# A change to a kernel

A Trainium2 kernel in raw Bass. Each change is traced through the code before it is run; then its result is given, and at the end why.

## The inputs

From the reference program:

~~~python
kernel_name = 'mk_prb_d1_jaxref_r8_ddfff2'
_drawn_inputs = setup_inputs
def setup_inputs(seed: int=0):
    np.random.seed(seed)
    _w = jnp.asarray
    def _L0_attn_setup():
        import jax, jax.numpy as jnp
        import numpy as np
        D_MODEL = 128
        N_HEADS = 16
        HEAD_DIM = D_MODEL // N_HEADS
        ROPE_BASE = 10000.0
        def _rope(q, k):
            S, Dh = (q.shape[1], q.shape[-1])
            inv_freq = 1.0 / ROPE_BASE ** (jnp.arange(0, Dh, 2, dtype=jnp.float32) / Dh)
            t = jnp.arange(S, dtype=jnp.float32)
            freqs = jnp.outer(t, inv_freq)
            emb = jnp.concatenate([freqs, freqs], axis=-1)
            cos = jnp.cos(emb)[None, :, None, :]
            sin = jnp.sin(emb)[None, :, None, :]
            def rotate_half(v):
                v1, v2 = (v[..., :Dh // 2], v[..., Dh // 2:])
                return jnp.concatenate([-v2, v1], axis=-1)
            return (q * cos + rotate_half(q) * sin, k * cos + rotate_half(k) * sin)
        key = jax.random.key(seed)
        ks = jax.random.split(key, 5)
        B, S = (1, 512)
        scale = 1.0 / np.sqrt(D_MODEL)
        x = jax.random.normal(ks[0], (B, S, D_MODEL), dtype=jnp.float32)
        Wq = jax.random.normal(ks[1], (D_MODEL, D_MODEL), dtype=jnp.float32) * scale
        Wk = jax.random.normal(ks[2], (D_MODEL, D_MODEL), dtype=jnp.float32) * scale
        Wv = jax.random.normal(ks[3], (D_MODEL, D_MODEL), dtype=jnp.float32) * scale
        Wo = jax.random.normal(ks[4], (D_MODEL, D_MODEL), dtype=jnp.float32) * scale
        return {'x': x, 'Wq': Wq, 'Wk': Wk, 'Wv': Wv, 'Wo': Wo}
    _L0_attn_in = _L0_attn_setup()
    def _L0_ffn_setup():
        import jax, jax.numpy as jnp
        import numpy as np
        B, N, C, F, E, K = (2, 256, 128, 512, 8, 2)
        key = jax.random.key(seed)
        k = jax.random.split(key, 6)
        xavier1 = float(np.sqrt(6.0 / (C + F)))
        xavier2 = float(np.sqrt(6.0 / (F + C)))
        return {'x': jax.random.normal(k[0], (B, N, C), dtype=jnp.float32), 'router_w': jax.random.normal(k[1], (E, C), dtype=jnp.float32) * 0.01, 'w1': jax.random.uniform(k[2], (E, F, C), dtype=jnp.float32, minval=-xavier1, maxval=xavier1), 'b1': jnp.zeros((E, F), dtype=jnp.float32), 'w2': jax.random.uniform(k[3], (E, C, F), dtype=jnp.float32, minval=-xavier2, maxval=xavier2), 'b2': jnp.zeros((E, C), dtype=jnp.float32)}
    _L0_ffn_in = _L0_ffn_setup()
    _d = {'L0_attn_x': _L0_attn_in['x'], 'L0_attn_Wq': _L0_attn_in['Wq'], 'L0_attn_Wk': _L0_attn_in['Wk'], 'L0_attn_Wv': _L0_attn_in['Wv'], 'L0_attn_Wo': _L0_attn_in['Wo'], 'L0_ffn_router_w': _L0_ffn_in['router_w'], 'L0_ffn_w1': _L0_ffn_in['w1'], 'L0_ffn_b1': _L0_ffn_in['b1'], 'L0_ffn_w2': _L0_ffn_in['w2'], 'L0_ffn_b2': _L0_ffn_in['b2']}
    _x0 = _d['L0_attn_x']
    _d['L0_attn_x'] = jax.random.normal(jax.random.fold_in(jax.random.key(seed), 1), (4, 1024, 128), dtype=_x0.dtype)
    del _x0
    return _d
def setup_inputs(seed=0):
    import zlib
    import numpy as np
    out = dict(_drawn_inputs(seed))
    spreads = {'L0_ffn_b1': (0.0, 0.1), 'L0_ffn_b2': (0.0, 0.1)}
    factors = {}
    for name, (base, spread) in spreads.items():
        noise = np.random.default_rng([zlib.crc32(name.encode()), seed]).standard_normal(out[name].shape)
        drawn = base * np.exp(spread * noise) if base else spread * noise
        out[name] = jnp.asarray(drawn.astype(out[name].dtype))
    for name, factor in factors.items():
        out[name] = (out[name] * factor).astype(out[name].dtype)
    return out
~~~

## The kernel

This version passes the check below. Parts that the changes do not touch are left out, as marked.

~~~python
from contextlib import ExitStack
import concourse.bass as bass
from concourse import mybir
F32 = mybir.dt.float32
BF16 = mybir.dt.bfloat16
F32R = mybir.dt.float32r
I32 = mybir.dt.int32
ACT = mybir.ActivationFunctionType
ALU = mybir.AluOpType
AX_X = mybir.AxisListType.X
P = 128
B, S, C = 4, 1024, 128
T = S // P
NT = B * T
H, DH = 16, 8
HG = 4
G = H // HG
UNITS = B * G
E, F = 8, 512
FC = F // P
HALF = 512
CK = HALF // P
PARTS = 2
KROWS = PARTS * PARTS * DH
KALL = KROWS + 2
HALF_P = P // 2
# ... lines 27 to 69 left out
def max_items():
    pieces = [[(0, 0, 0), (CK, 1, 1)], [(1, 0, 0), (CK + 1, 1, 1)], [(2, 0, 0)], [(CK + 2, 1, 1)], [(3, 0, 0)],
              [(CK + 3, 1, 1)]] + [[(qb, 0, 2)] for qb in range(CK, T)]
    return [(hp, subs) for subs in pieces for hp in range(PAIRS)]
def piece_width(qb, c):
    return min((qb + 1) * P - c * HALF, HALF)
def attention_steps():
    return [(c, kb, max(0, kb - 4 * c) * P) for c in range(2) for kb in range(4 * c + 4)]
def plan_items(counts, first, turn):
    steps = len(counts)
    plan, n = [[] for _ in range(steps)], 0
# ... lines 81 to 85 left out
def block_program(nc, x, w_projs, router, w_experts, b2, rope_t, consts, masks, out,
                  parts_d, zero_rows_d, heads_d, slots_in_d, slots_out_d, sums_d):
    ctx = ExitStack()
    with ctx:
        def sb(name, shape, dt=F32):
# ... lines 91 to 95 left out
        ITEMS, STEPS = max_items(), attention_steps()
        NI, NS = len(ITEMS), len(STEPS)
        MI = NI + 1
        SHARED = [HALF - q0 <= HALF // 2 for _, _, q0 in STEPS]
        BANKS = [2 if shared else HG for shared in SHARED]
        NB = sum(BANKS)
        def banks_before(u, n):
            return u * NB + sum(BANKS[:n])
# ... lines 104 to 115 left out
        k_high = sb("k_high", [P, 3 * HALF])
# ... lines 117 to 149 left out
        later_s = sb("later_s", [P, HALF], BF16)
# ... lines 151 to 155 left out
        probs = [sb(f"probs{i}", [P, HG, HALF]) for i in range(3)]
# ... lines 157 to 164 left out
        oraw = [xnT[:, i * HALF:(i + 1) * HALF] for i in range(2)]
        mx = [sb(f"mx{i}", [P, HG, 3, CK]) for i in range(2)]
# ... lines 167 to 170 left out
        hidden_scores = [q_high[:].bitcast(BF16)[:, g * HALF:(g + 1) * HALF] for g in range(4)]
# ... lines 172 to 181 left out
        bank = ctx.enter_context(nc.psum_tensor("bank", [P, 8, HALF], F32))
# ... lines 183 to 185 left out
        ms = [pair[2], pair[3]]
        names = """const_loaded w_loaded tab_loaded eps_ready table_loaded consts_ready pool_step
        ln_halves ln_stats ln_std ln_rstd xn_ready xnT_made xnT_ready
        q_made qs_made k_made ks_made q_used qs_used k_used ks_used roped ones_ready rows_zero rows_ready later_cleared later_ready
        q_first k_first q_split k_split stack_cleared zeros_stored masks_loaded v_made v_copied logits_made logits_copied """
        names += """rt_step rt_shifted rt_exped chosen_ready counted gT_made gT_kept routed
        zeros_ready slots_zeroed scattered counts_kept expert_known """
        names += """scores_made scores_read mneg_ready max_joined
        scoresT_made probs_made diag_seen diag_masked probs_used v_staged heads_copied """
        names += """experts_loaded w1_free w1_staged w2_free w2_staged xT_made xT_ready
        h_made hid_low hid_high y_made y_copied
        b2_zeroed b2_loaded combined sums_loaded sums_inverted att_ready sums_spread over_made
        proj_made out_stored"""
        s = {n: sem(n) for n in names.split()}
        parts_written = [[sem(f"{n}_parts_written{i}") for i in range(2)] for n in "qk"]
        x_loaded = [sem(f"x_loaded{b}") for b in range(B)]
        acc_loaded = [sem(f"acc_loaded{b}") for b in range(B)]
        sums_stored = [sem(f"sums_stored{b}") for b in range(B)]
        xt_loaded = [sem(f"xt_loaded{i}") for i in range(4)]
        y_stored = [sem(f"y_stored{i}") for i in range(4)]
        gathered = [sem(f"gathered{i}") for i in range(GOT)]
        late_loaded = [sem(f"late_loaded{i}") for i in range(B)]
        mrow_stored = [sem(f"mrow_stored{i}") for i in range(2)]
        stack_loaded = [sem(f"stack_loaded{i}") for i in range(4)]
        last_loaded = [sem(f"last_loaded{c}") for c in range(2)]
        heads_stored = [sem(f"heads_stored{i}") for i in range(2)]
        block = ctx.enter_context(nc.Block())
        FIRST, TURN = 8, 7
        LEAD = 2
        TILES_OF_STEP = [2, 2, 2, 1, 2, 2, 2, 0, 2, 2, 2, 1]
        plan = plan_items(TILES_OF_STEP, FIRST, TURN)
        assert sum(map(len, plan)) == NI
        AT_START = 2
        TILES_OF_STEP_0 = [2, 3, 3, 2, 3, 3, 2, 0, 0, 0, 0, 0]
        assert AT_START + sum(TILES_OF_STEP_0[:TURN]) == NI
        plan_0 = [[(1, AT_START + sum(TILES_OF_STEP_0[:j]) + i) for i in range(n)] if j < TURN else plan[j]
                  for j, n in enumerate(TILES_OF_STEP_0)]
        def plan_of(u, j):
            return (plan_0 if isinstance(u, int) and u == 0 else plan)[j]
        PREPARED = {(2, "k"): 1, (2, "ks"): 1, (2, "v"): 1, (2, "logits"): 1, (3, "q"): 1, (3, "qs"): 1, (3, "k"): 1,
                    (3, "ks"): 1, (3, "v"): 1, (3, "logits"): 2}
        def place_of(b, stage):
            return pair[(7 * b + ("turned", "q", "qs", "k", "ks", "v", None, "logits").index(stage)) % 2
                        if stage != "turned" else (7 * b - (b > 0)) % 2]
        def items_at(b, stage):
            keys = list(PREPARED)
            if (b, stage) not in PREPARED:
                return range(0)
            first = sum(PREPARED[k] for k in keys[:keys.index((b, stage))])
            return range(first, first + PREPARED[b, stage])
        WARM = [30, 35, 1, 10, 12, 6]
        HALFWAY = (LAST + 1) * MI + sum(ahead == 2 for step in plan for ahead, _ in step)
        PROJECTS = {(LAST + 3, 2): 0, (LAST + 3, 5): 1, (LAST + 3, 8): 2}
        FINISHES = {(LAST + 2, 11): 0, (LAST + 3, 2): 1, (LAST + 3, 5): 2}
        INVERTS = {8: 0, 9: 1, 10: 2}
        ACC_AT = [0, 3, TILES - 4, TILES - 2]
        SCATTERS = ([[0] * 12] * 2 + [[0, 0, 0, 1, 1, 1, 1, 1, 1, 0, 0, 1]] * 4 + [[0, 0, 0, 1, 1, 1, 1, 1, 0, 0, 0, 1]] * 5
                    + [[0, 0, 1, 1, 1, 1, 1, 1, 0, 0, 0, 0]])
        assert sum(map(sum, SCATTERS)) == 2 * NT
        TRANSFERS = [[0, 0, 0, 2, 2, 2, 2, 2, 2, 1, 1, 2], [1, 0, 0, 2, 2, 2, 2, 2, 2, 1, 1, 2],
                     [1, 0, 0, 2, 2, 2, 2, 2, 2, 1, 1, 2], [1, 1, 1, 2, 2, 2, 2, 2, 1, 0, 0, 0]]
# ... lines 247 to 255 stand in the diff
        def st_of(u, n, i):
            return st[(banks_before(u, n) + i) % 3]
        HEADS_AT = [3, NS - 1]
        def gather_order(n):
            return n // 4 * 2 + n % 2, n // 2 % 2
        @block.sync
        def _(sp):
            def load_x(b):
                sp.dma_start(x_all[:, b * T:(b + 1) * T, :],
                             x[b * S:(b + 1) * S, :].rearrange("(t p) c -> p t c", p=P)).then_inc(x_loaded[b], 16)
            load_x(0)
            sp.dma_start(const_s[:], consts).then_inc(s["const_loaded"], 16)
            sp.dma_start(masks_s, masks).then_inc(s["masks_loaded"], 16)
            sp.dma_start(w_proj[:], w_projs).then_inc(s["w_loaded"], 16)
            sp.dma_start(w_router[:], router).then_inc(s["w_loaded"], 16)
            load_x(1)
            for n in range(2):
                sp.dma_start(tabs[:, n, :], rope_t[n:n + 1, :, :].broadcast_to([H, DH, S])
                             ).then_inc(s["tab_loaded"], 16)
            for b in range(2, B):
                load_x(b)
            def keep_parts(b):
                for first, n, part, tile in (("q_first", 0, 0, high_q[b % 2]), ("k_first", 1, 0, high_k[b % 2]),
                                             ("q_split", 0, 1, rope_q[b % 2]), ("k_split", 1, 1, rope_k[b % 2])):
                    sp.wait_ge(s[first], b + 1)
                    sp.dma_start(parts_d[n, b * G:(b + 1) * G, :, part, :, :].rearrange("g h d s -> (g h) d s"), tile
                                 ).then_inc(parts_written[n][b % 2], 16)
            def load_ones(i):
                sp.wait_ge(s["stack_cleared"], i + 1)
                for g in range(2):
                    sp.dma_start(kstk[i][g][KROWS:KALL, :, :].bitcast(F32).rearrange("n h (t q) -> n (h t) q", q=P), one_rows
                                 ).then_inc(stack_loaded[i], 16)
            def zero_slots(i):
                tiles = slice(i * TILES // 4, (i + 1) * TILES // 4)
                sp.dma_start(slots_in_d.rearrange("(j p) c -> p j c", p=P)[:, tiles, :],
                             zeros.unsqueeze(1).broadcast_to([P, TILES // 4, C])).then_inc(s["slots_zeroed"], 16)
            def load_stacks(u, r):
                def rows(n, g, at, part, count):
                    src = parts_d[n, bass.ds(u, 1), :, part:part + count, :, :].rearrange(
                        "o (h g) a d s -> g (o a d) h s", g=2)[g]
                    sp.dma_start((qstk, kstk)[n][r][g][at * DH:(at + count) * DH, :, :].bitcast(F32), src
                                 ).then_inc(stack_loaded[r], 16)
                for g in range(2):
                    rows(1, g, 0, 0, 2)
                    rows(0, g, 0, 0, 2)
                    rows(0, g, 2, 0, 2)
                    rows(1, g, 2, 1, 1)
                    rows(1, g, 3, 0, 1)
                    sp.dma_start(qstk[r][g][KROWS:KALL, :, :].bitcast(F32).rearrange("n h s -> n (h s)"), zero_rows_d
                                 ).then_inc(stack_loaded[r], 16)
            def store_max_rows(u, par, halves=range(2)):
                sp.wait_ge(s["scores_read"], (u + 1) * MI)
                for g in halves:
                    for n in range(2):
                        row = KROWS + n
                        sp.dma_start(qstk[par][g][row:row + 1, :, :].bitcast(F32).rearrange(
                            "o h (t q) -> o (h t) q", q=P),
                            mrow[par % 2][(2 * g + n) * PAIRS * T:(2 * g + n + 1) * PAIRS * T, :]
                            ).then_inc(mrow_stored[par % 2], 16)
            def store_heads(u, c):
                sp.wait_ge(s["heads_copied"], 2 * u + c + 1)
                for h in range(HG):
                    sp.dma_start(heads_d[bass.ds(u, 1), h, :, c * HALF:(c + 1) * HALF].rearrange("u r q -> (u r) q"),
# ... lines 319 to 371 left out
            def load_last_sums():
                sp.wait_ge(heads_stored[0], 64 * UNITS)
                sp.wait_ge(heads_stored[1], 64 * (UNITS - 1))
                for to, c, u in ((0, 0, UNITS), (CK * H, 1, UNITS - 1)):
                    src = heads_d[LAST:u, :, DH, c * HALF:(c + 1) * HALF].rearrange("g h (k q) -> (g h) k q", q=P)
                    n = (u - LAST) * HG * CK
                    sp.dma_start(sums_s[to:to + n, B - 1, :], src).then_inc(s["sums_loaded"], 16)
            def spread_last():
                sp.wait_ge(s["sums_inverted"], B)
                for to, c, u in ((0, 0, UNITS), (CK * H, 1, UNITS - 1)):
                    n = (u - LAST) * HG
                    sp.dma_start(sums_d[B - 1, 0:n, c * HALF:(c + 1) * HALF].rearrange("h (k q) -> h k q", q=P),
                                 sums_s[to:to + n * CK, B - 1, :]).then_inc(sums_stored[B - 1], 16)
                sp.wait_ge(sums_stored[B - 1], 32)
                for c, u in ((0, UNITS), (1, UNITS - 1)):
                    n, cols = (u - LAST) * HG, slice(c * HALF, (c + 1) * HALF)
                    sp.dma_start(over_s[B - 1][0:n * DH, cols], sums_d[B - 1, 0:n, cols].unsqueeze(1).broadcast_to(
                        [n, DH, HALF])).then_inc(last_loaded[c], 16)
                    sp.dma_start(heads_s[B - 1][0:n * DH, cols], heads_d[LAST:u, :, 0:DH, cols].rearrange(
                        "g h d s -> (g h) d s")).then_inc(last_loaded[c], 16)
            def store_last(c):
                sp.wait_ge(s["scores_read"], UNITS * MI + B + c)
                sp.wait_ge(s["combined"], 2 * NT)
                t0 = (B - 1) * T + c * CK
                sp.dma_start(out[t0 * P:(t0 + CK) * P, :].rearrange("(t p) c -> p t c", p=P),
                             acc[:, t0:t0 + CK, :]).then_inc(s["out_stored"], 16)
            def store_out(b):
                sp.wait_ge(s["scores_read"], UNITS * MI + b + 1)
# ... lines 400 to 423 left out
            for b in range(B):
                keep_parts(b)
                if b == 0:
                    for written in parts_written:
                        sp.wait_ge(written[0], 16 * PARTS)
# ... lines 429 to 437 left out
            for written in parts_written:
                for i in range(2):
                    sp.wait_ge(written[i], 16 * PARTS * 2)
# ... lines 441 to 447 left out
        def _(pool):
# ... lines 449 to 451 left out
            def split(b):
                i = b % 2
                for n, (used, used2, t, r) in enumerate((("q_used", "qs_used", turned_q[i], rope_q[i]),
# ... lines 455 to 457 left out
                    pool.tensor_tensor(r, r, t, ALU.add).then_inc(s["roped"], 1)
# ... lines 459 to 484 left out
            pool.memset(later_s[:], 0.0).then_inc(s["later_cleared"], 1)
            pool.wait_ge(s["later_cleared"], 1)
            pool.affine_select(out=later_s[:, HALF - P:HALF], in_=later_s[:, HALF - P:HALF], compare_op=ALU.is_ge,
                               fill=-1e30, base=0, pattern=[[-1, P]], channel_multiplier=1
                               ).then_inc(s["later_ready"], 1)
# ... lines 490 to 514 left out
            def unit(u, r):
                for n, (c, kb, q0) in enumerate(STEPS):
# ... lines 517 to 539 left out
        def _(act):
# ... lines 541 to 558 left out
            def high(b, n):
                tile, r, first = ((high_q, rope_q, "q_first"), (high_k, rope_k, "k_first"))[n]
                if b >= 2:
                    act.wait_ge(parts_written[n][b % 2], 16 * PARTS)
# ... lines 563 to 590 left out
            def unit(u, begin=0, end=NS):
                for n in range(begin, end):
# ... lines 593 to 595 left out
                    for i in range(BANKS[n]):
                        act.wait_ge(s["scoresT_made"], banks_before(u, n) + i + 1)
                        if SHARED[n]:
                            to = probs[n % 3][:, i::2, q0:HALF]
                            src = st_of(u, n, i)[:, 0:2 * (HALF - q0)].rearrange("p (h q) -> p h q", h=2)
                        else:
                            to, src = probs[n % 3][:, i, q0:HALF], st_of(u, n, i)[:, 0:HALF - q0]
                        nc.scalar.activation(to, src, ACT.Exp, scale=SCALE).then_inc(s["probs_made"], 1)
            def tile_T(j, r):
                act.wait_ge(s["xT_made"], j + 1)
                nc.scalar.copy(xtT[r % 2], ms[r % 2][:, 2 * P:3 * P]).then_inc(s["xT_ready"], 1)
# ... lines 607 to 614 left out
            def tile(j, r):
# ... lines 616 to 621 left out
                for f in range(FC // 2):
                    nc.scalar.activation(hid[r % 2][:, f * P:(f + 1) * P], ms[r % 2][:, f * P:(f + 1) * P], ACT.Relu,
# ... lines 624 to 631 left out
                all_tiles(act, tile)
            for written in parts_written:
                act.wait_ge(written[1], 16 * PARTS * 2)
            act.wait_ge(stack_loaded[0], 32 + 12 * 16)
            act.wait_ge(s["scores_read"], MI)
            for n in range(2):
                act.dma_start(qstk[0][1][KROWS + n:KROWS + n + 1, :, :].bitcast(F32).rearrange(
                    "o h (t q) -> o (h t) q", q=P), mrow[0][(2 + n) * PAIRS * T:(3 + n) * PAIRS * T, :]
                    ).then_inc(mrow_stored[0], 16)
            unit(0)
            for u in range(1, LAST):
                unit(u)
            unit(LAST, 0, LEAD)
            experts()
            unit(LAST, LEAD)
            for u in range(LAST + 1, UNITS):
                unit(u)
        @block.vector
        def _(dve):
            v = nc.vector
            def row_stats(b):
                dve.wait_ge(x_loaded[b], 16)
                for t in range(b * T, (b + 1) * T):
                    last = v.bn_stats(halves[:, t, :], x_all[:, t, :])
                last.then_inc(s["ln_halves"], 1)
                dve.wait_ge(s["ln_halves"], b + 1)
                for t in range(b * T, (b + 1) * T):
                    last = v.bn_aggr(mean_var[:, t, :], halves[:, t, :])
                last.then_inc(s["ln_stats"], 1)
            def normalise(b):
                dve.wait_ge(s["ln_std"], b + 1)
                cols = slice(b * T, (b + 1) * T)
                v.reciprocal(rstd[:, cols], std[:, cols]).then_inc(s["ln_rstd"], 1)
                dve.wait_ge(s["ln_rstd"], b + 1)
                for t in range(b * T, (b + 1) * T):
                    last = v.tensor_scalar(xn_all[:, t, :], x_all[:, t, :], mean_var[:, t, 0:1], rstd[:, t:t + 1],
                                           ALU.subtract, ALU.mult)
                last.then_inc(s["xn_ready"], 1)
            def cosine(b, made, used, ps, t, n):
                dve.wait_ge(s[made], b + 1)
                if b >= 2:
                    dve.wait_ge(s["roped"], 2 * (b - 2) + n)
                v.tensor_tensor(t[b % 2], ps, cos_s, ALU.mult).then_inc(s[used], 1)
            def sine(b, made, used, written, ps, r):
                dve.wait_ge(s[made], b + 1)
                if b >= 2:
                    dve.wait_ge(written[b % 2], 16 * PARTS)
                v.tensor_tensor(r[b % 2], ps, sin_s, ALU.mult).then_inc(s[used], 1)
            def cos_q(b):
                cosine(b, "q_made", "q_used", place_of(b, "q"), turned_q, 1)
            def sin_q(b):
                sine(b, "qs_made", "qs_used", parts_written[0], place_of(b, "qs"), rope_q)
            def cos_k(b):
                cosine(b, "k_made", "k_used", place_of(b, "k"), turned_k, 2)
            def sin_k(b):
                sine(b, "ks_made", "ks_used", parts_written[1], place_of(b, "ks"), rope_k)
            def read_item(u, r, n):
                hp, subs = ITEMS[n]
                qb, c, a = subs[0]
# ... lines 691 to 704 stand in the diff
                to = mx[r % 2][:, 2 * hp:2 * hp + 2, a:a + len(subs), qb % CK]
                v.tensor_reduce(to, src.rearrange("p g (a k) -> p g a k", k=w), AX_X, ALU.max, negate=True
                                ).then_inc(s["scores_read"], 1)
            def early_items(b, stage):
                for n in items_at(b, stage):
                    read_item(0, 0, n)
            row_stats(0)
            normalise(0)
            row_stats(1)
            normalise(1)
            dve.wait_ge(s["tab_loaded"], 16 * 2)
            cos_q(0)
            sin_q(0)
            row_stats(2)
            cos_k(0)
            sin_k(0)
            normalise(2)
            row_stats(3)
            for b in range(1, B):
                cos_q(b)
                early_items(b, "q")
                sin_q(b)
                early_items(b, "qs")
                if b == 1:
                    normalise(3)
                cos_k(b)
                early_items(b, "k")
                sin_k(b)
                early_items(b, "ks")
                early_items(b, "v")
                early_items(b, "logits")
            k = Steps(dve, s["rt_step"])
            def wide(t):
                return t.unsqueeze(2).broadcast_to([P, NT, E])
            def step(ins):
                k.done(ins)
                k.settle()
            em = em8.unsqueeze(1).broadcast_to([P, NT, E])
            m0, m1, one1, one2 = rt
            dve.wait_ge(s["logits_copied"], B)
            dve.wait_ge(s["const_loaded"], 16)
            dve.wait_ge(s["xn_ready"], B)
            step(v.reduce_max(r_s[:, 0, :], logits[:], AX_X))
            v.tensor_tensor(m0, logits[:], wide(r_s[:, 0, :]), ALU.subtract).then_inc(s["rt_shifted"], 1)
            dve.wait_ge(s["rt_exped"], 1)
            step(v.reduce_sum(r_s[:, 1, :], m1, AX_X))
            step(v.reciprocal(r_s[:, 0, :], r_s[:, 1, :]))
            step(v.tensor_tensor(m1, m1, wide(r_s[:, 0, :]), ALU.mult))
            for n, one in enumerate((one1, one2)):
                step(v.reduce_max(share[:, n, :], m1, AX_X))
                step(v.tensor_tensor(m0, m1, wide(share[:, n, :]), ALU.is_equal))
                step(v.tensor_tensor(m0, m0, em, ALU.mult))
                step(v.tensor_reduce(r_s[:, 1, :], m0, AX_X, ALU.min))
                step(v.tensor_tensor(one, em, wide(r_s[:, 1, :]), ALU.is_equal))
                if n == 0:
                    step(v.scalar_tensor_tensor(m1, one, -2.0, m1, ALU.mult, ALU.add))
            flat = "p t e -> p (t e)"
            v.tensor_tensor(chosen_b, one1.rearrange(flat), one2.rearrange(flat), ALU.add
                            ).then_inc(s["chosen_ready"], 1)
            dve.wait_ge(s["consts_ready"], 1)
            def split_max(u, r):
                dve.wait_ge(s["scores_read"], u * MI + NI)
                m = mx[r % 2]
# ... lines 768 to 771 left out
                for g in range(2):
                    last = v.tensor_copy(neg[:, 0, g, :, :].bitcast(F32R), least[:, g, :, :])
                last.then_inc(s["mneg_ready"], 1)
                dve.wait_ge(s["mneg_ready"], 2 * u + 1)
                for g in range(2):
                    last = v.tensor_tensor(neg[:, 1, g, :, :].bitcast(F32R), least[:, g, :, :], neg[:, 0, g, :, :],
                                           ALU.subtract)
                last.then_inc(s["mneg_ready"], 1)
            def copy_rows(u, r):
                dve.wait_ge(s["scores_made"], u * MI + MI)
# ... lines 782 to 789 left out
                src = ms[(r * MI + NI) % 2][0:2 * HG * T, 0:P]
# ... lines 791 to 820 left out
            def combine(n):
# ... lines 822 to 826 left out
                v.scalar_tensor_tensor(acc[:, t, :], got[n % GOT], share[:, k2, t:t + 1], acc[:, t, :], ALU.mult,
                                       ALU.add).then_inc(s["combined"], 1)
            def invert_sums(b):
                dve.wait_ge(s["sums_loaded"], 16 * (B + 1) if b == B - 1 else 16 * (B - 1))
                rows = slice(0, (2 * H - HG) * CK if b == B - 1 else P)
# ... lines 832 to 835 left out
            def add_projection(b):
# ... lines 837 to 839 left out
                v.tensor_tensor(a, ms[(UNITS * MI + b) % 2], a, ALU.add).then_inc(s["scores_read"], 1)
# ... lines 841 to 853 left out
            def tile(j, r):
# ... lines 855 to 858 left out
                for f in range(FC // 2, FC):
                    v.tensor_scalar(hid[r % 2][:, f * P:(f + 1) * P],
                                    ms[r % 2][:, HALF + (f - 2) * P:HALF + (f - 1) * P],
                                    w_s[r % 2][:, F + f:F + f + 1], 0.0, ALU.add, ALU.max).then_inc(s["hid_high"], 1)
# ... lines 863 to 876 left out
            for n in range(sum(PREPARED.values()), NI):
# ... lines 878 to 880 left out
            total, upto, place, _ = rt2
# ... lines 882 to 885 left out
            dve.wait_ge(s["counted"], 1)
            v.tensor_copy(place, earlier).then_inc(s["counts_kept"], 1)
            v.tensor_copy(total.rearrange(et, e=E), inblock).then_inc(s["counts_kept"], 1)
            def first_slots():
                dve.wait_ge(s["counts_kept"], 2)
                step(v.tensor_tensor_scan(upto, inner, total, 0.0, ALU.mult, ALU.add))
                count = upto.rearrange(et, e=E)[:, :, NT - 1:NT].rearrange("p e o -> p (e o)")
                step(v.tensor_scalar(r_i[:, 0, :], count, float(ROUND - 1), None, ALU.add))
                bits = ROUND.bit_length() - 1
                step(v.tensor_scalar(r_i[:, 1, :], r_i[:, 0, :], bits, bits, ALU.logical_shift_right,
                                     ALU.logical_shift_left))
                step(v.tensor_copy(r_e[:, 0, :], r_i[:, 1, :]))
            def next_slots():
                step(v.memset(r_e[:, 3, :], 1.0))
                step(v.tensor_tensor_scan(r_e[:, 1, :], r_e[:, 3, :], r_e[:, 0, :], 0.0, ALU.mult, ALU.add))
                step(v.tensor_tensor(r_e[:, 2, :], r_e[:, 1, :], r_e[:, 0, :], ALU.subtract))
            def places():
                step(v.tensor_tensor(upto, upto, total, ALU.subtract))
                step(v.tensor_tensor(upto.rearrange(et, e=E), upto.rearrange(et, e=E),
                                     r_e[:, 2, :].unsqueeze(2).broadcast_to([P, E, NT]), ALU.add))
                step(v.tensor_tensor(place, place, upto.rearrange("p (e t) -> p t e", e=E), ALU.add))
            def slots_of(n):
                step(v.tensor_tensor(m0, (one1, one2)[n], place, ALU.mult))
                step(v.reduce_sum(r_s[:, n, :], m0, AX_X))
                step(v.tensor_copy(slot[:, n, :], r_s[:, n, :]))
                if n:
                    dve.sem_inc(s["routed"], 1)
            def share_out():
                step(v.scalar_tensor_tensor(r_s[:, 2, :], share[:, 0, :], 1e-9, share[:, 1, :], ALU.add, ALU.add))
                step(v.reciprocal(r_s[:, 3, :], r_s[:, 2, :]))
                step(v.tensor_tensor(share[:], share[:], r_s[:, 3, :].unsqueeze(1).broadcast_to([P, 2, NT]), ALU.mult))
            def gates_out():
                step(v.tensor_tensor(gates[:], one1, wide(share[:, 0, :]), ALU.mult))
                step(v.tensor_tensor(m1, one2, wide(share[:, 1, :]), ALU.mult))
                v.tensor_tensor(gates[:], gates[:], m1, ALU.add).then_inc(s["chosen_ready"], 1)
            def expert_tiles():
                dve.wait_ge(s["chosen_ready"], 2)
                step(v.tensor_tensor(below, r_e[:, 1, :].unsqueeze(1).broadcast_to([P, TILES, E]),
                                     starts.unsqueeze(2).broadcast_to([P, TILES, E]), ALU.is_le))
            def expert_ends():
                step(v.reduce_sum(ends, below, AX_X))
                step(v.tensor_scalar(expert[:], ends, float(E - 1), None, ALU.min))
                dve.sem_inc(s["expert_known"], 1)
            def rank(u, j):
                if (u, j) == (0, TURN):
                    first_slots()
                if (u, j) == (0, TURN + 1):
                    next_slots()
                if (u, j) == (0, TURN + 2):
                    places()
                if (u, j) == (1, TURN):
                    slots_of(0)
                if (u, j) == (1, TURN + 2):
                    slots_of(1)
                if (u, j) == (2, TURN):
                    share_out()
                if (u, j) == (2, TURN + 2):
                    gates_out()
                if (u, j) == (3, TURN):
# ... lines 945 to 950 stand in the diff
            for c, n in ((0, H), (1, H - HG)):
                dve.wait_ge(last_loaded[c], 32)
                at = slice(0, n * DH), slice(c * HALF, (c + 1) * HALF)
                v.tensor_tensor(heads_s[B - 1][at], heads_s[B - 1][at], over_s[B - 1][at], ALU.mult
                                ).then_inc(s["att_ready"], 1)
            dve.wait_ge(s["sums_spread"], 1)
            v.reciprocal(over_last, st[0]).then_inc(s["over_made"], 1)
            dve.wait_ge(s["over_made"], 1)
            v.tensor_tensor(heads_last, oraw[1], over_last, ALU.mult).then_inc(s["att_ready"], 1)
            for c in range(2):
                dve.wait_ge(s["proj_made"], B + c)
                dve.wait_ge(s["combined"], 2 * NT)
                t0 = (B - 1) * T + c * CK
                a = acc[:, t0:t0 + CK, :].rearrange("p t c -> p (t c)")
                at = ms[(UNITS * MI + B - 1) % 2][:, c * HALF:(c + 1) * HALF]
                v.tensor_tensor(a, at, a, ALU.add).then_inc(s["scores_read"], 1)
        @block.tensor
        def _(pe):
            mm = nc.tensor.matmul
            def keep_warm(n, to):
                for _ in range(n):
                    mm(bank[:, to, :], ones_b[:], ones_b[:].unsqueeze(1).broadcast_to([P, CK, P]), start=True, stop=True)
            def turn_rows(b):
                pe.wait_ge(s["xn_ready"], b + 1)
                if b:
                    pe.wait_ge(s["ks_used"], b)
                for t in range(T):
                    last = nc.tensor.transpose(place_of(b, "turned")[:, t * P:(t + 1) * P], xn_all[:, b * T + t, :], ident)
                last.then_inc(s["xnT_made"], 1)
            def project_rows(b, w, stage, made):
                for c in range(2):
                    last = mm(place_of(b, stage)[:, c * HALF:(c + 1) * HALF], w_proj[:, w, :],
                              xnTs[b % 2][:, c * HALF:(c + 1) * HALF], start=True, stop=True)
                last.then_inc(s[made], 1)
            def early_items(b, stage):
                for n in items_at(b, stage):
                    if n == 0:
                        pe.wait_ge(stack_loaded[0], stack_count(0, 0))
                        pe.wait_ge(s["consts_ready"], 1)
                    score_item(0, 0, n)
            def sequence(b):
                pe.wait_ge(s["xnT_ready"], b + 1)
                project_rows(b, 0, "q", "q_made")
                early_items(b, "q")
                if b:
                    pe.wait_ge(s["logits_copied"], b)
                project_rows(b, 1, "qs", "qs_made")
                early_items(b, "qs")
                pe.wait_ge(s["q_used"], b + 1)
                project_rows(b, 2, "k", "k_made")
                early_items(b, "k")
                pe.wait_ge(s["qs_used"], b + 1)
                project_rows(b, 3, "ks", "ks_made")
                early_items(b, "ks")
                pe.wait_ge(s["k_used"], b + 1)
                for t in range(T):
                    last = mm(place_of(b, "v")[:, t * C:(t + 1) * C], xnTs[b % 2][:, t * P:(t + 1) * P],
                              w_proj[:, 4, :], start=True, stop=True)
                last.then_inc(s["v_made"], 1)
                early_items(b, "v")
                if b + 1 < B:
                    turn_rows(b + 1)
                pe.wait_ge(s["v_copied"], b + 1)
                for t in range(T):
                    last = mm(place_of(b, "logits")[:, t * E:(t + 1) * E], xnTs[b % 2][:, t * P:(t + 1) * P],
                              w_router[:], start=True, stop=True)
                last.then_inc(s["logits_made"], 1)
                early_items(b, "logits")
            def count_tokens():
                pe.wait_ge(s["ks_used"], B)
                pe.wait_ge(s["chosen_ready"], 1)
                mm(bank[:, 3, 0:NT * E], before_b[:], chosen_b, start=True, stop=True)
                mm(bank[:, 3, NT * E:2 * NT * E], ones_b[:], chosen_b, start=True, stop=True).then_inc(s["counted"], 1)
            def turn_gates():
                pe.wait_ge(s["probs_made"], banks_before(LAST, LEAD))
                pe.wait_ge(s["chosen_ready"], 2)
                for a in range(2):
                    last = nc.tensor.transpose(bank[:, 2, a * P:(a + 1) * P],
                                               gates[:, a * NT // 2:(a + 1) * NT // 2, :].rearrange("p t e -> p (t e)"),
                                               ident)
                last.then_inc(s["gT_made"], 1)
            def score_item(u, r, n):
                hp, subs = ITEMS[n]
# ... lines 1034 to 1040 stand in the diff
                    for g in range(2):
                        col = g * HALF + i * w
                        last = mm(at[:, col:col + w], qstk[r][g][:, hp, qb * P:(qb + 1) * P],
                                  kstk[r][g][:, hp, c * HALF:c * HALF + w], start=not both or i == 0,
                                  stop=not diagonal)
                    if both and i:
                        for k in range(2):
                            for g in range(2):
                                to = at[:, g * HALF:g * HALF + 2 * w].rearrange("p (i k) -> p i k", i=2)
                                rows = slice(g * HALF_P, (g + 1) * HALF_P)
                                last = mm(to[:, :, w - P + k * HALF_P:w], pick_b[k][rows, :],
                                          hide_b[k][rows, :].unsqueeze(1).broadcast_to([HALF_P, 2, P - k * HALF_P]),
                                          start=False, stop=k == 1)
                    elif diagonal and not both:
                        for k in range(2):
                            for g in range(2):
                                col = g * HALF + i * w + w - P + k * HALF_P
                                rows = slice(g * HALF_P, (g + 1) * HALF_P)
                                last = mm(at[:, col:col + P - k * HALF_P], pick_b[k][rows, :], hide_b[k][rows, :],
                                          start=False, stop=k == 1)
                last.then_inc(s["scores_made"], 1)
            def turn_max(u, r):
                pe.wait_ge(s["mneg_ready"], 2 * u + 2)
                pe.wait_ge(s["scores_read"], u * MI + NI - 1)
                nc.tensor.transpose(ms[(r * MI + NI) % 2][:, 0:P], mneg[r % 2][:], ident
                                    ).then_inc(s["scores_made"], 1)
            def score(u, r, n, h):
                c, kb, q0 = STEPS[n]
                hp, g = divmod(h, 2)
                i, col = (g, hp * (HALF - q0)) if SHARED[n] else (h, 0)
                at = banks_before(u, n) + i
                if col == 0 and at >= 3:
                    pe.wait_ge(s["probs_made"], at - 2)
                made = mm(st_of(u, n, i)[:, col:col + HALF - q0], kstk[r][g][:, hp, kb * P:(kb + 1) * P],
                          qstk[r][g][:, hp, c * HALF + q0:(c + 1) * HALF], start=True, stop=True)
                if not SHARED[n] or hp == PAIRS - 1:
                    made.then_inc(s["scoresT_made"], 1)
            def first_products(u, r, n):
                c, kb, q0 = STEPS[n]
                if n == 0:
                    pe.wait_ge(s["v_staged"], u + 1)
                if kb == 0 and (c or past(u)):
                    pe.wait_ge(s["heads_copied"], 2 * u + c)
                pe.wait_ge(s["probs_made"], banks_before(u, n + 1))
                if kb >= 4 * c:
                    pe.wait_ge(s["diag_masked"], u * 8 + c * 4 + (kb - 4 * c) + 1)
                last = products(r, n, q0, middle(n))
                if not in_two(n):
                    last.then_inc(s["probs_used"], 1)
            def second_products(r, n):
                if in_two(n):
                    products(r, n, middle(n), HALF).then_inc(s["probs_used"], 1)
            def in_two(n):
                c, kb, q0 = STEPS[n]
                return q0 <= P
            def middle(n):
                q0 = STEPS[n][2]
                return (q0 + HALF) // 2 if in_two(n) else HALF
            def products(r, n, begin, end):
                c, kb, _ = STEPS[n]
                for h in range(HG):
                    last = mm(pv[32 * h:32 * h + 32, begin:end], vst[r % 2][:, kb, h, :], probs[n % 3][:, h, begin:end],
                              start=kb == 0 and begin == 0, stop=kb == 4 * c + 3)
                return last
            def unit(u, r):
                for j in range(NS):
# ... lines 1107 to 1112 left out
                    if SHARED[n]:
                        both = [range(HG), ()]
                    else:
                        both = [range(2), range(2, HG)]
                    for i, heads in enumerate(both):
# ... lines 1118 to 1136 left out
            def hidden(j, r):
                at = ms[r % 2]
                pe.wait_ge(s["xT_ready"], j + 1)
                pe.wait_ge(s["w1_staged"], j + 1)
                for f in range(FC):
                    col = f * P if f < 2 else HALF + (f - 2) * P
                    last = mm(at[:, col:col + P], w_s[r % 2][:, f * P:(f + 1) * P], xtT[r % 2],
                              start=True, stop=True)
                    if f % 2:
                        last.then_inc(s["h_made"], 1)
            def turn_tile(j, r):
# ... lines 1148 to 1150 left out
                nc.tensor.transpose(ms[r % 2][:, 2 * P:3 * P], xt[r % 4], ident).then_inc(s["xT_made"], 1)
            def results(j, r):
# ... lines 1153 to 1157 left out
                for f in range(FC):
                    last = mm(pv[:, 0:C], hid[r % 2][:, f * P:(f + 1) * P],
                              w_s[r % 2][:, F + FC + f * C:F + FC + (f + 1) * C], start=f == 0, stop=f == FC - 1)
                last.then_inc(s["y_made"], 1)
# ... lines 1162 to 1177 left out
            def bias_rows(ps, b, c):
                bt = (b % 2) * T + c * CK
                mm(ps, gT[:, b // 2, :], b2_blk[:, bt:bt + CK, :].rearrange("p t c -> p (t c)"),
                   start=True, stop=False)
            def project(b):
                at = ms[(UNITS * MI + b) % 2]
                pe.wait_ge(s["att_ready"], b + 1)
                pe.wait_ge(s["scores_read"], UNITS * MI + b - 1)
                pe.wait_ge(s["b2_loaded"], 16 * (NT // 2))
                for c in range(2):
                    ps = at[:, c * HALF:(c + 1) * HALF]
                    bias_rows(ps, b, c)
                    for t in range(CK):
                        col = (c * CK + t) * P
                        last = mm(ps[:, t * C:(t + 1) * C], heads_s[b][:, col:col + P],
                                  w_proj[:, 5, :], start=False, stop=t == CK - 1)
                last.then_inc(s["proj_made"], 1)
# ... lines 1195 to 1205 left out
            for n in range(sum(PREPARED.values()), NI):
# ... lines 1207 to 1215 left out
            pe.wait_ge(s["scores_read"], MI + AT_START)
# ... lines 1217 to 1226 left out
            at = ms[(UNITS * MI + B - 1) % 2]
            pe.wait_ge(s["scores_read"], UNITS * MI + B - 2)
            for c, n in ((0, H), (1, H - HG)):
                pe.wait_ge(s["att_ready"], B + c)
                ps = at[:, c * HALF:(c + 1) * HALF]
                bias_rows(ps, B - 1, c)
                for t in range(CK):
                    col = (c * CK + t) * P
                    last = mm(ps[:, t * C:(t + 1) * C], heads_s[B - 1][0:n * DH, col:col + P],
                              w_proj[0:n * DH, 5, :], start=False, stop=c == 0 and t == CK - 1)
                if c == 0:
                    last.then_inc(s["proj_made"], 1)
            pe.wait_ge(s["att_ready"], B + 2)
            for t in range(CK):
                last = mm(ps[:, t * C:(t + 1) * C], heads_last[:, t * P:(t + 1) * P], w_proj[:, 6, :],
                          start=False, stop=t == CK - 1)
            last.then_inc(s["proj_made"], 1)
def kernel(L0_attn_x, L0_attn_Wq, L0_attn_Wk, L0_attn_Wv, L0_attn_Wo, L0_ffn_router_w, L0_ffn_w1, L0_ffn_b1,
# ... lines 1245 to 1285 left out
    args.append(nc.dram_tensor("parts_d", (2, UNITS, HG, PARTS, DH, S), F32, kind="Internal").ap())
# ... lines 1287 to 1294 left out
~~~

## The check

Each version is built for the chip and then run in the instruction-level simulator with its race detector on. The run must end, and the outputs must be finite and agree with the reference within bounds. A version can fail by a data race, a semaphore race, a deadlock, NaN or inf, wrong values, a read of memory that it has not written, or a refusal by the build. The simulator fills memory that was never written with NaN and refuses most reads of bytes that still belong to an earlier tile.

## Change 1, to the kernel above

~~~diff
--- before.py
+++ after.py
@@ -247,9 +247,9 @@
         COMBINES = [[0, 0, 0, 0, 2, 2, 2, 2, 2, 2, 1, 1], [2, 1, 0, 0, 2, 2, 2, 2, 2, 2, 1, 1],
                     [2, 1, 0, 0, 2, 2, 2, 2, 2, 2, 1, 1], [2, 1, 1, 1, 2, 2, 2, 2, 2, 1, 0, 0]]
         assert sum(map(sum, TRANSFERS)) == sum(map(sum, COMBINES)) == 2 * NT
+        MASKED = sum(subs[0][0] // CK == subs[0][1] for _, subs in ITEMS)
         def hides(u, n):
-            subs = ITEMS[n][1]
-            return u > 0 and len(subs) == 1 and subs[0][0] // CK == subs[0][1]
+            return u > 0 and ITEMS[n][1][0][0] // CK == ITEMS[n][1][0][1]
         def share_of(table, r, i):
             before = sum(map(sum, table[:r])) + sum(table[r][:i])
             return range(before, before + table[r][i])
@@ -691,14 +691,16 @@
                 w = piece_width(qb, c)
                 dve.wait_ge(s["scores_made"], u * MI + n + 1)
                 if hides(u, n):
-                    if hides(u, n - 2) or u > 1:
-                        earlier_read = u * MI + n - 2 if hides(u, n - 2) else (u - 1) * MI + n + 6
+                    if n >= 2 or u > 1:
+                        earlier_read = u * MI + n - 2 if n >= 2 else (u - 1) * MI + MASKED + n - 2
                         dve.wait_ge(s["scores_read"], earlier_read + 1)
-                    for g in range(2):
-                        last = v.tensor_tensor_reduce(
-                            hidden_scores[n % 2 * 2 + g][:, 0:w], ms[(r * MI + n) % 2][:, g * HALF:g * HALF + w],
-                            later_s[:, HALF - w:HALF], -1.0, 3e38, ALU.add, ALU.min,
-                            mx[r % 2][:, 2 * hp + g, a, qb % CK:qb % CK + 1])
+                    for i, (qb, c, a) in enumerate(subs):
+                        for g in range(2):
+                            last = v.tensor_tensor_reduce(
+                                hidden_scores[n % 2 * 2 + g][:, i * w:(i + 1) * w],
+                                ms[(r * MI + n) % 2][:, g * HALF + i * w:g * HALF + (i + 1) * w],
+                                later_s[:, HALF - w:HALF], -1.0, 3e38, ALU.add, ALU.min,
+                                mx[r % 2][:, 2 * hp + g, a, qb % CK:qb % CK + 1])
                     last.then_inc(s["scores_read"], 1)
                     return
                 src = ms[(r * MI + n) % 2].rearrange("p (g k) -> p g k", g=2)[:, :, 0:len(subs) * w]
@@ -945,6 +947,8 @@
                     expert_tiles()
                 if (u, j) == (3, TURN + 2):
                     expert_ends()
+            dve.wait_ge(parts_written[0][0], 16 * PARTS * 2)
+            dve.wait_ge(s["later_ready"], 1)
             for n in range(AT_START):
                 read_item(1, 1, n)
             all_units(dve, unit, None, experts)
@@ -1034,7 +1038,7 @@
                 at = ms[(r * MI + n) % 2]
                 if not (isinstance(u, int) and u * MI + n < 2):
                     pe.wait_ge(s["scores_read"], u * MI + n - 1)
-                both = len(subs) == 2 and all(qb // CK == c for qb, c, _ in subs)
+                both = len(subs) == 2 and all(qb // CK == c for qb, c, _ in subs) and not hides(u, n)
                 for i, (qb, c, _) in enumerate(subs):
                     w = piece_width(qb, c)
                     diagonal = qb // CK == c and not hides(u, n)
~~~

### Trace

1. The hunks.
 - Hunk 1 adds `MASKED`. It also drops `len(subs) == 1` from `hides`, so two-piece items are hidden too when u > 0.
 - Hunk 2 (`read_item`, DVE) changes the wait on `scores_read` and loops over the pieces. It touches `hidden_scores` (bytes of `q_high`), `ms`, `later_s` and `mx`.
 - Hunk 3 (DVE) adds waits on `parts_written[0][0]` and `later_ready` before the `AT_START` items.
 - Hunk 4 (`score_item`, PE) makes `both` false for hidden items.

2. The items. CK is 4 and T is 8. `mx` has four rows and `PAIRS` divides HG by two heads (`hp, g = divmod(h, 2)`), so there are two hp values per piece list.
 - n=0,1 hold (0,0,0),(4,1,1).
 - n=2,3 hold (1,0,0),(5,1,1).
 - n=4,5 hold (2,0,0), n=6,7 hold (6,1,1), n=8,9 hold (3,0,0), n=10,11 hold (7,1,1).
 - n=12..19 hold qb 4..7 with c=0.

 NI is 20 and MI is 21. `subs[0][0] // CK == subs[0][1]` holds for n=0..11, so `MASKED` is 12. For n=12, 4//4=1 differs from 0. In items 0..3 the second piece is diagonal too (4//4=1, 5//4=1), so testing only the first piece classifies both.

3. Widths. Does the single `w`, taken from the first piece, fit the second?
 - n=0: `piece_width(0,0)` is 128 and `piece_width(4,1)` is 640-512 = 128.
 - n=2: 256 and 768-512 = 256.

 They are equal. Destination columns are [0:128],[128:256] for n=0 and [0:256],[256:512] for n=2, inside the 512-column slice. PSUM columns `g * HALF + i * w` match the PE's `col = g * HALF + i * w`. All three tensor widths are w.

4. Mask values. `later_s` is zero except the last 128 columns, where `affine_select` keeps q-k >= 0 and fills -1e30. For w=128, `later_s[:, 384:512]` is exactly the diagonal block. For w=256, [256:512] is 128 zeros and then the block, which is right for qb=1 and for qb=5 counted from 512. Each instruction forms -(score + mask) and takes the minimum, the negated maximum that the other path gets with `negate=True`. Destinations for n=0 are a=0 and a=1 at column 0, the same cells as the old `a:a + len(subs)` range. Each piece uses its own qb and a from the loop. The 1e30 in the bf16 output is finite.

5. PE flags. For u>0 and n=0, `both` is False and `diagonal` is False. Each matmul runs with `start=True, stop=True`, g=0 and g=1 in separate banks, i=0 and then i=1 in disjoint columns of the same bank. Could the second start destroy the first piece? The Trainium skill's PSUM page says that `first_mm` clears written bits over the bank, never data, and nothing accumulates onto piece 0 afterwards. Both mask branches are skipped (`both and i`, `diagonal and not both`), so the mask is neither lost nor applied twice. Unit 0 has `hides` False and keeps its old path. PE and DVE use the same u and n in `hides`, so they agree. `last` is the i=1, g=1 matmul, and matmuls complete in order, so `scores_made` covers all four.

6. Reuse of `hidden_scores`. The slot is n%2*2+g.
 - First trips, u=1, n=0 and 1: `n >= 2 or u > 1` is False, no wait, and no earlier hidden item exists.
 - u=1, n=2: earlier_read = 21+0, wait 22; item 0 of unit 1 raises the count to 22.
 - Middle, n=4: wait 21+2+1 = 24, which item 2 gives.
 - Last, n=11: wait 21+9+1 = 31, which item 9 gives.
 - u=2, n=0: earlier_read = 21+12-2 = 31, wait 32. Item 10 of unit 1 raises it to 32, and it is the last writer of slots 0 and 1. For n=1, wait 33 is item 11.

 Old code started this cycle at n=4 with `(u - 1) * MI + n + 6`, also items 10 and 11. All counts come from earlier DVE instructions: unit 1's items finish before `TURN`, by the assertion on `TILES_OF_STEP_0`, and the unit-2 items follow. No wait on DVE's own future arises. Within one item the four outputs are disjoint.

7. First use of `q_high`. Item (1,0) now writes there at `AT_START`, where before the first hidden item was n=4 in step 1 of unit 0. Who else holds those bytes? `high_q` tiles are stored by SP's `keep_parts`. Each batch gives `parts_written[0][b % 2]` two increments of 16, so b=0 and b=2 give 64 = `16 * PARTS * 2`. The new wait needs the whole total, so no partial DMA can meet it. The store of `rope_q` in batch 2 waits for `q_split`, the sign that the split has been made from the high part. The exact alias of `high_q` to `q_high` is in lines left out; `hidden_scores` takes 4*512 bf16 = 1024 fp32 columns, one S-wide tile, which agrees with waiting only on the even-batch semaphore. Whether an odd-batch tile shares those bytes cannot be seen.

8. Could that wait hang? The increments need SP's `keep_parts(2)`, fed by Pool and ACT from `cos_q(2)` and `sin_q(2)`, which DVE issued long before. SP's waits in lines 429 to 437 are not shown. PE had to load unit 0 stacks for DVE to get this far, and ACT separately waits for all of `parts_written[1]` before unit 0. No visible edge returns to DVE's `AT_START` items.

9. `later_s`. Items 0 and 1 read it earlier than before. The added `dve.wait_ge(s["later_ready"], 1)` follows Pool's memset and select, its only increment. Pool issues both in its setup, ahead of `unit`, so the wait ends.

10. Legality and `mx` ordering. `tensor_tensor_reduce` has one PSUM input, one SBUF input and an SBUF output, the same form as the old hidden items; both SBUF tensors start at partition 0. The cells of `mx[r % 2]` that items 0..3 write are the cells they wrote before, at the same points in DVE order, after `split_max` of the unit that last used the buffer. Four DVE instructions with one increment on the last sit on a strict FIFO engine. PE refills the bank only on `u * MI + n - 1`, the count after item n-2's last read.

11. Weighing. The mask, columns, flags and counts all agree by hand. The riskiest new access is the bf16 write into `q_high` at item (1,0), closed by `dve.wait_ge(parts_written[0][0], 16 * PARTS * 2)` as far as the printed lines show. The remaining doubt is the unseen layout of `high_q`, where an overlap would appear as a data race. The forecast is a pass.

Verdict before the run: it passes the check (chance of passing: 90 in 100).

### Result

The version passed the check. It also gave the right result on a Trainium2 chip.

## Why change 1 passed

A near version failed with a data race:

~~~text
RaceCondition: Single-core race (core 0)
READ(later_s) without proper synchronization with prior op WRITE(later_s) which is Pool instruction #35, but this READ is only synchronized with Pool instructions through #32.
Prior Instruction I-827 :  PL Memset out=[dt.bfloat16@later_s_set:[[512, 128], [1, 512]]] mode=Const constant=0  update:S[later_cleared]++1
[cut]
~~~

From that version to this one:

~~~diff
--- before.py
+++ after.py
@@ -948,4 +948,6 @@
                 if (u, j) == (3, TURN + 2):
                     expert_ends()
+            dve.wait_ge(parts_written[0][0], 16 * PARTS * 2)
+            dve.wait_ge(s["later_ready"], 1)
             for n in range(AT_START):
                 read_item(1, 1, n)
~~~

The edit makes items 0 to 3 hidden for u > 0. The first read of `later_s` and first bf16 write into `hidden_scores` therefore move from item 4 of unit 1, inside unit 0's steps, to `read_item(1, 1, n)` in the `AT_START` loop. That is where it could most easily break.

`dve.wait_ge(s["later_ready"], 1)` keeps the read right. Pool's memset increments `later_cleared`, the `affine_select` waits for that, and only the select increments `later_ready`; one wait orders both writes before DVE. The near version lacks the two waits, and its message reports the READ of `later_s` against Pool #35, the memset updating `later_cleared`, with DVE ordered only through #32. The rule comes from the code and message: a read on another engine needs a wait that covers its producer.

The other wait, `dve.wait_ge(parts_written[0][0], 16 * PARTS * 2)`, requires 64, all four stores of batches 0 and 2, before `q_high` is overwritten. The printed part of the message does not show that hazard, and no run that lacks this wait alone is shown.

The rest holds by count. Item 2 of unit 1 waits for 22, item 0 of unit 2 for 32, which item 10 of unit 1 gives. `both` is false for hidden items, so each piece gets its mask once, from DVE.

The trace in hindsight. Step 9 decided it, with step 7 for the other buffer. Step 8 is false in "ACT separately waits for all of `parts_written[1]`": the loop waits on `written[1]` of each entry, so on `parts_written[0][1]` and `parts_written[1][1]`, the odd batches of q and k. Step 8 is also false in "PE had to load unit 0 stacks": SP issues those loads in `load_stacks`, and PE only waits on `stack_loaded[0]`. The conclusion there, that the run ends, stands.

Step 7 rested partly on the unseen layout of `high_q`; step 8 on SP's left-out waits; step 10 on the partly printed `split_max` for reuse of `mx`. The pass settles the hang, and shows that the race detector found no overlap with an odd-batch tile. The counts in steps 2, 3 and 6 recount correctly.

To carry over. When a change makes an earlier item use a mask or a reused scratch buffer, find the new first read and first write on that engine. Check that waits ahead of them cover the mask's last producer and every store still reading the buffer.
